# A change to a kernel

A Trainium2 kernel in Tile for eight cores. Each change is traced through the code before it is run; then its result is given, and at the end why.

## The inputs

From the reference program:

~~~python
kernel_name = 'mk_metaformer_d1_conv_nhwc512_r4_fe1062'
_drawn_inputs = setup_float32
def setup_float32(seed: int=0):
    np.random.seed(seed)
    _w = jnp.asarray
    def _rec_inputs():
        import jax
        import jax.numpy as jnp
        _gk = jax.random.key(0)
        x = -0.000125 + 0.9999 * jax.random.normal(jax.random.fold_in(_gk, 1), (16, 16, 16, 128), jnp.float32)
        return x
    x = _rec_inputs()
    def _L0_conv_setup():
        import jax, jax.numpy as jnp
        import numpy as np
        B, H, W, C = (16, 16, 16, 128)
        DIM, VDIM = (64, 64)
        key = jax.random.key(0)
        ks = jax.random.split(key, 5)
        s = 0.02
        return {'x': jax.random.normal(ks[0], (B, H, W, C), jnp.float32), 'Wq': jax.random.normal(ks[1], (C, DIM), jnp.float32) * s, 'bq': jnp.zeros((DIM,), jnp.float32), 'Wk': jax.random.normal(ks[2], (C, VDIM), jnp.float32) * s, 'bk': jnp.zeros((VDIM,), jnp.float32), 'Wv': jax.random.normal(ks[3], (C, VDIM), jnp.float32) * s, 'bv': jnp.zeros((VDIM,), jnp.float32), 'Wr': jax.random.normal(ks[4], (DIM, C), jnp.float32) * s, 'br': jnp.zeros((C,), jnp.float32)}
    _L0_conv_all = _L0_conv_setup()
    _L0_conv_in = {k: v for k, v in _L0_conv_all.items() if k in ('Wq', 'bq', 'Wk', 'bk', 'Wv', 'bv', 'Wr', 'br')}
    del _L0_conv_all
    def _L0_ffn_setup():
        import jax, jax.numpy as jnp
        import numpy as np
        NUM_EXPERTS = 8
        TOP_K = 2
        key = jax.random.key(0)
        ks = jax.random.split(key, 6)
        B, S, D, F, E = (2, 512, 128, 384, NUM_EXPERTS)
        scale = 0.02
        return {'x': jax.random.normal(ks[0], (B, S, D), dtype=jnp.float32), 'Wg': jax.random.normal(ks[1], (D, E), dtype=jnp.float32) * scale, 'W1': jax.random.normal(ks[2], (E, D, F), dtype=jnp.float32) * scale, 'W2': jax.random.normal(ks[3], (E, F, D), dtype=jnp.float32) * scale, 'W3': jax.random.normal(ks[4], (E, D, F), dtype=jnp.float32) * scale, 'b3': jax.random.normal(ks[5], (E, F), dtype=jnp.float32) * scale}
    _L0_ffn_all = _L0_ffn_setup()
    _L0_ffn_in = {k: v for k, v in _L0_ffn_all.items() if k in ('Wg', 'W1', 'W2', 'W3', 'b3')}
    del _L0_ffn_all
    return {'x': x, 'L0_conv_Wq': _L0_conv_in['Wq'], 'L0_conv_bq': _L0_conv_in['bq'], 'L0_conv_Wk': _L0_conv_in['Wk'], 'L0_conv_bk': _L0_conv_in['bk'], 'L0_conv_Wv': _L0_conv_in['Wv'], 'L0_conv_bv': _L0_conv_in['bv'], 'L0_conv_Wr': _L0_conv_in['Wr'], 'L0_conv_br': _L0_conv_in['br'], 'L0_ffn_Wg': _L0_ffn_in['Wg'], 'L0_ffn_W1': _L0_ffn_in['W1'], 'L0_ffn_W2': _L0_ffn_in['W2'], 'L0_ffn_W3': _L0_ffn_in['W3'], 'L0_ffn_b3': _L0_ffn_in['b3']}
def setup_float32(seed=0):
    import zlib
    import numpy as np
    out = dict(_drawn_inputs(seed))
    spreads = {'L0_conv_bq': (0.0, 0.8),
     'L0_conv_bk': (0.0, 0.8),
     'L0_conv_bv': (0.0, 0.8),
     'L0_conv_br': (0.0, 0.1)}
    factors = {'L0_conv_Wq': 8.0,
     'L0_conv_Wk': 8.0,
     'L0_conv_Wv': 8.0,
     'L0_conv_Wr': 8.0,
     'L0_ffn_Wg': 8.0,
     'L0_ffn_W1': 7.884,
     'L0_ffn_W2': 7.832,
     'L0_ffn_W3': 7.863,
     'L0_ffn_b3': 8.0}
    for name, (base, spread) in spreads.items():
        noise = np.random.default_rng([zlib.crc32(name.encode()), seed]).standard_normal(out[name].shape)
        drawn = base * np.exp(spread * noise) if base else spread * noise
        out[name] = jnp.asarray(drawn.astype(out[name].dtype))
    for name, factor in factors.items():
        out[name] = (out[name] * factor).astype(out[name].dtype)
    return out
def setup_inputs():
    return {k: jnp.asarray(v).astype(jnp.bfloat16) for k, v in setup_float32(0).items()}
~~~

## The kernel

This version passes the check below.

~~~python
import concourse.bass as bass
import concourse.tile as tile
from concourse import mybir
from concourse.masks import make_identity
BF = mybir.dt.bfloat16
F32 = mybir.dt.float32
ALU = mybir.AluOpType
ACTF = mybir.ActivationFunctionType
AX = mybir.AxisListType
NB = 2
TOK = 256
C = 128
DIM = 64
E = 8
F = 384
NF = 3
GC = 144
SENTINEL = 3.0e38
def input_shard_spec():
    return {"x": (("core_a", "core_b", "hbm"), None, None, None)}
def kernel(tc, ins, outs):
    nc = tc.nc
    out = outs[0]
    with (
        tc.sbuf_pool(name="const", bufs=1) as cp,
        tc.sbuf_pool(name="work", bufs=2) as wp,
        tc.sbuf_pool(name="moe", bufs=8) as mp,
        tc.psum_pool(name="acc", bufs=1) as accp,
        tc.psum_pool(name="hg", bufs=2) as hgp,
        tc.psum_pool(name="scr", bufs=1) as scp,
    ):
        x_sb = [cp.tile([128, 2, C], BF, name=f"x{b}") for b in range(NB)]
        wvk = cp.tile([128, 128], BF, name="wvk")
        wq = cp.tile([128, DIM], BF, name="wq")
        rw = cp.tile([DIM, GC], BF, name="rw")
        wg = cp.tile([128, E], BF, name="wg")
        bq = cp.tile([DIM, 1], BF, name="bq")
        br = cp.tile([128, 1], BF, name="br")
        w1 = cp.tile([128, E, F], BF, name="w1")
        w3n = cp.tile([E, F], BF, name="w3n")
        w3p = cp.tile([128, E, F], BF, name="w3p")
        w2 = cp.tile([128, E, NF, C], BF, name="w2")
        def load_x(b):
            nc.sync.dma_start(
                out=x_sb[b][:],
                in_=ins["x"][b].rearrange("h w c -> (h w) c").rearrange("(p j) c -> p j c" if b == 0 else "(j p) c -> p j c", j=2),
            )
        def load_w(dst, src, e0):
            nc.sync.dma_start(out=dst[:, e0:e0 + 4], in_=src[e0:e0 + 4].rearrange("e d f -> d e f"))
        def load_w2(e0):
            nc.sync.dma_start(out=w2[:, e0:e0 + 4, :, :],
                              in_=ins["L0_ffn_W2"][e0:e0 + 4].rearrange("e (p j) d -> p e j d", j=NF))
        load_x(0)
        nc.sync.dma_start(out=wq[:], in_=ins["L0_conv_Wq"][:, :])
        load_x(1)
        nc.sync.dma_start(out=rw[:, 0:128], in_=ins["L0_conv_Wr"][:, :])
        nc.sync.dma_start(out=wg[:], in_=ins["L0_ffn_Wg"][:, :])
        nc.sync.dma_start(out=wvk[:, 0:64], in_=ins["L0_conv_Wk"][:, :])
        nc.sync.dma_start(out=wvk[:, 64:128], in_=ins["L0_conv_Wv"][:, :])
        load_w(w3p, ins["L0_ffn_W3"], 0)
        def load_rest():
            load_w(w1, ins["L0_ffn_W1"], 4)
            load_w2(0)
            load_w2(4)
        def pair(shape, dt, name):
            return [cp.tile(shape, dt, name=f"{name}_{b}") for b in range(NB)]
        warm = cp.tile([1, 8], F32, name="warm")
        ident = cp.tile([128, 128], BF, name="ident")
        zero = cp.tile([128, 256], BF, name="zero")
        nhalf = cp.tile([128, 2], F32, name="nhalf")
        iw = cp.tile([128, 136], BF, name="iw")
        cent = cp.tile([128, 128], BF, name="cent")
        idh = cp.tile([128, 128], BF, name="idh")
        b127 = cp.tile([128, 1], F32, name="b127")
        s127 = cp.tile([128, 1], F32, name="s127")
        top = cp.tile([128, NB, 2, 8], F32, name="top")
        wglo = cp.tile([128, E], BF, name="wglo")
        wrT = cp.tile([128, DIM], BF, name="wrT")
        wqT = cp.tile([DIM, 128], BF, name="wqT")
        wqr = cp.tile([128, GC], BF, name="wqr")
        acc = [accp.tile([128, 2, 136], F32, name=f"acc{b}") for b in range(NB)]
        st = pair([128, 2, 9], F32, "st")
        mv = pair([128, 2, 2], F32, "mv")
        rs = pair([128, 2], F32, "rs")
        xn = pair([128, 2, C], BF, "xn")
        xnT = pair([128, TOK], BF, "xnT")
        xT = pair([128, TOK], BF, "xT")
        nm = pair([128, 1], F32, "nm")
        ex = pair([128, TOK], BF, "ex")
        sm = pair([128, 1], F32, "sm")
        rv = pair([128, 1], F32, "rv")
        kx = pair([128, 2, 64], BF, "kx")
        xq = pair([128, 2, GC], BF, "xq")
        vm = pair([64, TOK], BF, "vm")
        m_sb = pair([64, GC], BF, "m_sb")
        st2 = pair([128, 2, 9], F32, "st2")
        mv2 = pair([128, 2, 2], F32, "mv2")
        rs2 = pair([128, 2], F32, "rs2")
        xt = pair([128, 2, C], BF, "xt")
        xtT = pair([128, 2, 128], BF, "xtT")
        xt1 = pair([128, 2, 128], BF, "xt1")
        lg = pair([128, 2, 8], F32, "lg")
        m8 = pair([128, 2, 8], F32, "m8")
        half = pair([128, 2], F32, "half")
        rep = pair([128, 2, 8], F32, "rep")
        nb = pair([128, 2], F32, "nb")
        nmr = pair([128, 2], F32, "nmr")
        th = pair([128, 2, 8], F32, "th")
        mask = pair([128, 2, 8], F32, "mask")
        cw = pair([128, 2, 8], BF, "cw")
        cT = pair([8, 2, 128], BF, "cT")
        cb = pair([128, E, 2, 128], BF, "cb")
        xC = pair([128, E, 2, 128], BF, "xC")
        P = {}
        small = [nc.vector, nc.gpsimd]
        def scr(b, shape, dt, name):
            return scp.tile(shape, dt, name=name, tag=f"scr{b}")
        def rstd(r, var):
            nc.gpsimd.tensor_tensor(r, var, nhalf[:], op=ALU.pow)
        def set_eps(s, eps):
            nc.vector.memset(s[:, :, 6:8], 0.0)
            nc.vector.memset(s[:, :, 8:9], 128.0 * eps)
        def stats(b):
            for j in range(2):
                nc.vector.bn_stats(out=st[b][:, j, 0:6], in_=x_sb[b][:, j, :])
            for j in range(2):
                nc.vector.bn_aggr(out=mv[b][:, j, :], in_=st[b][:, j, :])
        def x_norm(b, j):
            nc.vector.tensor_scalar(xn[b][:, j, :], x_sb[b][:, j, :], mv[b][:, j, 0:1], rs[b][:, j:j + 1],
                                    op0=ALU.subtract, op1=ALU.mult)
        def x_transpose(b):
            pt = hgp.tile([128, 2, 128], BF, name="pt2", tag="ph")
            for j in range(2):
                nc.tensor.transpose(pt[:, j, :], x_sb[b][:, j, :], ident[:])
            nc.scalar.copy(xT[b][:], pt[:].rearrange("p j t -> p (j t)"))
        def xn_transpose(b):
            pt = P["pt", b] = scr(b, [128, 2, 128], BF, "pt")
            for j in range(2):
                nc.tensor.transpose(pt[:, j, :], xn[b][:, j, :], ident[:])
        def xnT_copy(b):
            nc.vector.tensor_copy(xnT[b][:], P["pt", b][:].rearrange("p j t -> p (j t)"))
        def kv(b):
            pk = P["pk", b] = scr(b, [128, 512], F32, "pk")
            nc.tensor.matmul(pk[:, 0:TOK], lhsT=wvk[:], rhs=xnT[b][:], start=True, stop=True)
        def kv_max(b):
            nc.vector.tensor_reduce(nm[b][:], P["pk", b][:, 0:TOK], axis=AX.X, op=ALU.max, negate=True)
        def kv_exp(b):
            nc.scalar.activation(out=ex[b][:], in_=P["pk", b][:, 0:TOK], func=ACTF.Exp, bias=nm[b][:], scale=1.0, accum_out=sm[b][:])
        def k_transpose(b):
            pt = P["pt3", b] = scr(b, [128, 2, 64], BF, "pt3")
            for j in range(2):
                nc.tensor.transpose(pt[:, j, :], ex[b][0:64, j * 128:(j + 1) * 128], ident[0:64, 0:64])
        def kx_copy(b):
            nc.vector.tensor_copy(kx[b][:], P["pt3", b][:])
        def kv_recip(b):
            nc.vector.reciprocal(rv[b][:], sm[b][:])
        def v_norm(b):
            small[b].tensor_scalar(vm[b][:], ex[b][64:128, :], rv[b][64:128, :], None, op0=ALU.mult)
        def q_mm(b):
            pq = P["pq", b]
            for j in range(2):
                nc.tensor.matmul(pq[:, j, :], lhsT=xnT[b][:, j * 128:(j + 1) * 128], rhs=wqr[:], start=False, stop=True, skip_group_check=True)
        def q_bias(b):
            pq = P["pq", b] = hgp.tile([128, 2, GC], F32, name="pq", tag="ph")
            nc.tensor.matmul(pq[:], lhsT=bq[:].to_broadcast([64, 128]), rhs=rw[:].unsqueeze(1).to_broadcast([64, 2, GC]),
                             start=True, stop=False, skip_group_check=True)
        def m_mm(b):
            pm = P["pm", b] = scr(b, [128, 512], F32, "pm")
            for j in range(2):
                nc.tensor.matmul(pm[0:64, 0:GC], lhsT=kx[b][:, j, :], rhs=xq[b][:, j, :], start=(j == 0), stop=(j == 1))
        def m_scale(b):
            if b == 0:
                nc.vector.tensor_scalar_mul(m_sb[b][:], P["pm", b][0:64, 0:GC], rv[b][0:64, :])
            else:
                nc.scalar.mul(m_sb[b][:], P["pm", b][0:64, 0:GC], rv[b][0:64, :])
        def acc_base(b):
            brb = br[:].to_broadcast([128, 128])
            kw = dict(stop=False, skip_group_check=True)
            nc.tensor.matmul(acc[b][:], lhsT=brb, rhs=iw[:].unsqueeze(1).to_broadcast([128, 2, 136]), start=True, **kw)
            nc.tensor.matmul(acc[b][:, :, 128:136], lhsT=brb, rhs=wglo[:].unsqueeze(1).to_broadcast([128, 2, 8]), start=False, **kw)
            for j in range(2):
                xTj = xT[b][:, j * 128:(j + 1) * 128]
                nc.tensor.matmul(acc[b][:, j, :], lhsT=xTj, rhs=iw[:], start=False, **kw)
                nc.tensor.matmul(acc[b][:, j, 128:136], lhsT=xTj, rhs=wglo[:], start=False, **kw)
        def acc_attn(b):
            for j in range(2):
                vj = vm[b][:, j * 128:(j + 1) * 128]
                nc.tensor.matmul(acc[b][:, j, :], lhsT=vj, rhs=m_sb[b][:, 0:136], start=False, stop=False, skip_group_check=True)
                nc.tensor.matmul(acc[b][:, j, 128:136], lhsT=vj, rhs=m_sb[b][:, 136:144], start=False, stop=True, skip_group_check=True)
        def prep_wg():
            ps = P["g0"] = hgp.tile([128, 512], F32, name="g0", tag="pg")
            nc.tensor.matmul(ps[:, 0:8], lhsT=cent[:], rhs=wg[:], start=True, stop=True)
        def prep_wg_copy():
            nc.vector.tensor_copy(iw[:, 128:136], P["g0"][:, 0:8])
            nc.vector.tensor_sub(wglo[:], P["g0"][:, 0:8], iw[:, 128:136])
        def prep_t():
            ps = hgp.tile([128, 512], BF, name="g2", tag="ph")
            nc.tensor.transpose(ps[0:64, 0:128], wq[:], ident[:])
            nc.scalar.copy(wqT[:], ps[0:64, 0:128])
        def prep_rt():
            ps = hgp.tile([128, 512], BF, name="g1", tag="ph")
            nc.tensor.transpose(ps[:, 0:64], rw[:, 0:128], ident[0:64, 0:64])
            nc.scalar.copy(wrT[:], ps[:, 0:64])
        def prep_rg():
            ps = hgp.tile([128, 512], F32, name="g3", tag="pg")
            nc.tensor.matmul(ps[0:64, 0:8], lhsT=wrT[:], rhs=iw[:, 128:136], start=True, stop=False)
            nc.tensor.matmul(ps[0:64, 0:8], lhsT=wrT[:], rhs=wglo[:], start=False, stop=True)
            P["rg"] = ps
        def prep_rg_copy():
            ps = P["rg"]
            nc.vector.tensor_copy(rw[:, 128:136], ps[0:64, 0:8])
            nc.vector.tensor_sub(rw[:, 136:144], ps[0:64, 0:8], rw[:, 128:136])
        def prep_qr():
            ps = P["qr"] = hgp.tile([128, 512], F32, name="g4", tag="ph")
            nc.tensor.matmul(ps[:, 0:GC], lhsT=wqT[:], rhs=rw[:], start=True, stop=True)
        def prep_qr_copy():
            nc.scalar.copy(wqr[:], P["qr"][:, 0:GC])
        w3neg = tc.dram_tile([E * F], BF, name="w3neg")
        def w3_neg():
            nc.scalar.mul(w3n[:], w3n[:], -1.0)
            nc.sync.dma_start(out=w3neg[:].rearrange("(p f) -> p f", p=E), in_=w3n[:])
            load_w(w3p, ins["L0_ffn_W3"], 4)
            load_w(w1, ins["L0_ffn_W1"], 0)
        def w3_fold(e0):
            n = 4 * F
            nc.gpsimd.dma_start(out=w3p[0:127, e0:e0 + 4, :].rearrange("p e f -> p (e f)"),
                                in_=w3neg[e0 * F:e0 * F + n].rearrange("(o f) -> o f", o=1).to_broadcast([127, n]),
                                accum_op=ALU.add)
        def w3_bias():
            nc.sync.dma_start(out=w3p[127:128, :, :], in_=ins["L0_ffn_b3"].rearrange("e f -> (e f)").rearrange("(o e f) -> o e f", o=1, e=E))
        def pe_keep_busy(n, w=256):
            for _ in range(n):
                nc.tensor.matmul(acc[1][:].rearrange("p j c -> p (j c)")[:, 0:w], lhsT=zero[:, 0:128], rhs=zero[:, 0:w], start=True, stop=True)
        def ln_stats(b):
            for j in range(2):
                nc.vector.bn_stats(out=st2[b][:, j, 0:6], in_=acc[b][:, j, 0:128])
            for j in range(2):
                nc.vector.bn_aggr(out=mv2[b][:, j, :], in_=st2[b][:, j, :])
            rstd(rs2[b][:], mv2[b][:, :, 1])
        def gate_lg(b):
            (nc.vector.tensor_copy if b == 0 else nc.scalar.copy)(lg[b][:], acc[b][:, :, 128:136])
        def gate_top(b):
            for j in range(2):
                nc.vector.max(out=m8[b][:, j, :], in_=lg[b][:, j, :])
            nc.vector.tensor_copy(top[:, b, :, 0:2], m8[b][:, :, 0:2])
            nc.vector.tensor_add(half[b][:], m8[b][:, :, 0], m8[b][:, :, 1])
            for j in range(2):
                nc.vector.match_replace(out=rep[b][:, j, :], in_to_replace=top[:, b, j, :], in_values=lg[b][:, j, :],
                                        imm_value=-SENTINEL)
        def gate_mask(b):
            nc.vector.tensor_tensor(mask[b][:], rep[b][:], lg[b][:], op=ALU.not_equal)
        def gate_bias(b):
            nc.vector.scalar_tensor_tensor(nb[b][:], in0=half[b][:], scalar=-0.5, in1=rs2[b][:], op0=ALU.mult, op1=ALU.mult)
        def ln_apply(b, j):
            nc.vector.tensor_scalar(xt[b][:, j, :], acc[b][:, j, 0:128], mv2[b][:, j, 0:1], rs2[b][:, j:j + 1],
                                    op0=ALU.subtract, op1=ALU.mult)
        def ln_bias(b):
            nc.vector.scalar_tensor_tensor(nmr[b][:], in0=mv2[b][:, :, 0], scalar=-1.0, in1=rs2[b][:], op0=ALU.mult, op1=ALU.mult)
        def ln_apply_act(b, j):
            nc.scalar.activation(out=xt[b][:, j, :], in_=acc[b][:, j, 0:128], func=ACTF.Identity,
                                 scale=rs2[b][:, j:j + 1], bias=nmr[b][:, j:j + 1])
        def xt_transpose_act(b):
            pt = scr(b, [128, 2, 128], BF, "pt4")
            for j in range(2):
                nc.tensor.transpose(pt[:, j, :], xt[b][:, j, :], ident[:])
            nc.scalar.copy(xtT[b][:], pt[:])
            nc.gpsimd.tensor_scalar(xt1[b][:], xtT[b][:], s127[:], b127[:], op0=ALU.mult, op1=ALU.add)
        def gate_tanh(b, js=(0, 1)):
            for j in js:
                nc.scalar.activation(out=th[b][:, j, :], in_=lg[b][:, j, :], func=ACTF.Tanh,
                                     scale=rs2[b][:, j:j + 1], bias=nb[b][:, j:j + 1])
        def xt_transpose(b, j):
            pt = P["pt4", b, j] = hgp.tile([128, 128], BF, name="pt4", tag="pg")
            nc.tensor.transpose(pt[:], xt[b][:, j, :], ident[:])
        def xtT_copy(b, j):
            nc.vector.tensor_copy(xtT[b][:, j, :], P["pt4", b, j][:])
        def xt1_copy(b, j):
            if j == 0:
                nc.scalar.activation(out=xt1[b][:, j, :], in_=P["pt4", b, j][:], func=ACTF.Identity, scale=s127[:], bias=b127[:])
            else:
                nc.gpsimd.tensor_scalar(xt1[b][:, j, :], xtT[b][:, j, :], s127[:], b127[:], op0=ALU.mult, op1=ALU.add)
        def gate_cw(b, j=slice(0, 2)):
            nc.vector.scalar_tensor_tensor(cw[b][:, j, :], in0=th[b][:, j, :], scalar=1.0, in1=mask[b][:, j, :], op0=ALU.add, op1=ALU.mult)
        def gate_cwT(b, js=(0, 1)):
            pt = P["pt5", b] = hgp.tile([128, 2, 128], BF, name="pt5", tag="pg") if b == 0 else scr(1, [128, 2, 128], BF, "pt5")
            for j in js:
                nc.tensor.transpose(pt[0:8, j, :], cw[b][:, j, :], ident[:])
        def gate_cT(b, j):
            if b == 0:
                nc.vector.tensor_scalar_mul(cT[b][:, j, :], P["pt5", b][0:8, j, :], 0.5)
            else:
                nc.scalar.mul(cT[b][:, j, :], P["pt5", b][0:8, j, :], 0.5)
        def bcast_pe(b, j, e0, n, t):
            pb = P["pb", b, j, e0] = scr(t, [128, n, 128], F32, "pb")
            for i in range(n):
                nc.tensor.matmul(pb[:, i, :], lhsT=cw[b][:, j, e0 + i:e0 + i + 1].to_broadcast([128, 128]), rhs=idh[:], start=True, stop=True)
        def xc_dve(b, j, e0, i0, n):
            nc.vector.tensor_mul(xC[b][:, e0 + i0:e0 + i0 + n, j, :], P["pb", b, j, e0][:, i0:i0 + n, :],
                                 xt1[b][:, j:j + 1, :].to_broadcast([128, n, 128]))
        def cb_act(b, j, e0, n):
            nc.scalar.copy(cb[b][:, e0:e0 + n, j, :], P["pb", b, j, e0][:])
        def xc_pool_j(b, j, e0, n):
            for e in range(e0, e0 + n):
                nc.gpsimd.tensor_mul(xC[b][:, e, j, :], xt1[b][:, j, :], cb[b][:, e, j, :])
        def bcast_dma(b, j0, e0):
            for e in range(e0, E):
                nc.sync.dma_start(out=cb[b][:, e, j0:, :], in_=cT[b][e:e + 1, j0:, :].unsqueeze(1).to_broadcast([1, 128, 2 - j0, 128]))
        def xc_pool(b, j0, e0):
            for e in range(e0, E):
                nc.gpsimd.tensor_mul(xC[b][:, e, j0:, :], xt1[b][:, j0:, :], cb[b][:, e, j0:, :])
        NU = E * NF // 4
        NT = 4 * NU
        acts = {}
        def unit(k):
            t, u = divmod(k, NU)
            return t // 2, t % 2, [divmod(4 * u + i, NF) for i in range(4)], u == NU - 1
        def moe_h(k, act=True):
            if k >= NT:
                return
            b, j, ef, _ = unit(k)
            ph = P["h", k] = hgp.tile([128, 4, 128], F32, name="ph", tag="ph")
            for i, (e, f) in enumerate(ef):
                nc.tensor.matmul(ph[:, i, :], lhsT=w1[:, e, f::NF], rhs=xtT[b][:, j, :], start=True, stop=True)
            if act:
                moe_s(k)
        def moe_s(k):
            s = P["s", k] = mp.tile([128, 4, 128], BF, name="s")
            nc.scalar.activation(out=s[:], in_=P["h", k][:], func=ACTF.Silu)
        def moe_g(k, act=True):
            if k >= NT:
                return
            b, j, ef, _ = unit(k)
            P["g", k] = []
            for i0, n, tag in ((0, 4, "pg"),) if k < NT - 1 else ((0, 2, "pg"), (2, 2, "ph")):
                pg = hgp.tile([128, 4, 128], F32, name="pg", tag=tag)
                for i in range(i0, i0 + n):
                    e, f = ef[i]
                    nc.tensor.matmul(pg[:, i, :], lhsT=w3p[:, e, f::NF], rhs=xC[b][:, e, j, :], start=True, stop=True)
                P["g", k].append((i0, n, pg))
            if act:
                moe_act(k)
        def moe_act(k):
            act = P["act", k] = mp.tile([128, 4, 128], BF, name="act")
            for i0, n, pg in P["g", k]:
                nc.vector.tensor_mul(act[:, i0:i0 + n, :], pg[:, i0:i0 + n, :], P["s", k][:, i0:i0 + n, :])
        def moe_o(k):
            if k < 0:
                return
            b, j, ef, last = unit(k)
            act = P["act", k]
            for i, (e, f) in enumerate(ef):
                nc.tensor.matmul(acc[b][:, j, 0:128], lhsT=act[:, i, :], rhs=w2[:, e, f, :],
                                 start=False, stop=(last and i == 3), skip_group_check=True)
        ET = mybir.EngineType
        with tc.manual_schedule(engines={ET.PE, ET.Activation, ET.DVE, ET.Pool, ET.SP}):
            nc.vector.memset(warm[:], 0.0)
            nc.scalar.activation(out=warm[:], in_=warm[:], func=ACTF.Exp)
            nc.vector.memset(zero[:], 0.0)
            nc.vector.memset(nhalf[:], -0.5)
            for b in range(NB):
                set_eps(st[b], 1e-6)
                set_eps(st2[b], 1e-5)
            nc.vector.memset(top[:], SENTINEL)
            make_identity(nc, ident[:])
            nc.gpsimd.dma_start(out=w3n[:], in_=ins["L0_ffn_W3"][:, 127, :])
            nc.gpsimd.dma_start(out=bq[:], in_=ins["L0_conv_bq"][:].rearrange("(p o) -> p o", o=1))
            pe_keep_busy(8)
            stats(0)
            rstd(rs[0][:], mv[0][:, :, 1])
            nc.gpsimd.dma_start(out=br[:], in_=ins["L0_conv_br"][:].rearrange("(p o) -> p o", o=1))
            x_transpose(0)
            nc.vector.tensor_copy(iw[:, 0:128], ident[:])
            nc.vector.tensor_scalar_mul(idh[:], ident[:], 0.5)
            nc.vector.tensor_scalar_add(cent[:], ident[:], -1.0 / 128.0)
            nc.vector.tensor_copy(b127[:], ident[:, 127:128])
            nc.vector.tensor_scalar(s127[:], ident[:, 127:128], -1.0, 1.0, op0=ALU.mult, op1=ALU.add)
            prep_t()
            pe_keep_busy(3)
            stats(1)
            w3_neg()
            x_transpose(1)
            prep_rt()
            prep_wg()
            pe_keep_busy(2)
            pe_keep_busy(1, 128)
            x_norm(0, 0)
            x_norm(0, 1)
            rstd(rs[1][:], mv[1][:, :, 1])
            w3_fold(0)
            w3_fold(4)
            w3_bias()
            load_rest()
            prep_wg_copy()
            xn_transpose(0)
            xnT_copy(0)
            prep_rg()
            prep_rg_copy()
            kv(0)
            pe_keep_busy(1, 128)
            prep_qr()
            pe_keep_busy(2)
            prep_qr_copy()
            q_bias(0)
            kv_max(0)
            kv_exp(0)
            x_norm(1, 0)
            q_mm(0)
            nc.scalar.copy(xq[0][:], P["pq", 0][:])
            k_transpose(0)
            acc_base(0)
            x_norm(1, 1)
            xn_transpose(1)
            nc.scalar.copy(xnT[1][:], P["pt", 1][:].rearrange("p j t -> p (j t)"))
            kx_copy(0)
            kv_recip(0)
            m_mm(0)
            q_bias(1)
            kv(1)
            q_mm(1)
            nc.scalar.copy(xq[1][:], P["pq", 1][:])
            v_norm(0)
            m_scale(0)
            kv_max(1)
            kv_exp(1)
            acc_attn(0)
            pe_keep_busy(4)
            k_transpose(1)
            nc.scalar.activation(out=warm[:], in_=ex[1][0:1, 0:8], func=ACTF.Silu)
            ln_stats(0)
            pe_keep_busy(6)
            acc_base(1)
            gate_lg(0)
            gate_top(0)
            gate_bias(0)
            gate_tanh(0)
            nc.scalar.copy(kx[1][:], P["pt3", 1][:])
            ln_apply(0, 0)
            ln_apply(0, 1)
            gate_mask(0)
            gate_cw(0, slice(0, 1))
            xt_transpose(0, 0)
            xtT_copy(0, 0)
            xt1_copy(0, 0)
            xt_transpose(0, 1)
            bcast_pe(0, 0, 0, 4, 0)
            gate_cw(0, slice(1, 2))
            xtT_copy(0, 1)
            kv_recip(1)
            v_norm(1)
            xt1_copy(0, 1)
            moe_h(0)
            xc_dve(0, 0, 0, 0, 2)
            moe_h(1, act=False)
            m_mm(1)
            m_scale(1)
            moe_s(1)
            xc_dve(0, 0, 0, 2, 2)
            moe_g(0, act=False)
            gate_cwT(0, (1,))
            gate_cT(0, 1)
            bcast_dma(0, 1, 0)
            moe_act(0)
            moe_h(2)
            bcast_pe(0, 0, 4, 4, 1)
            cb_act(0, 0, 4, 4)
            xc_pool_j(0, 0, 4, 2)
            acc_attn(1)
            ln_stats(1)
            gate_lg(1)
            xc_pool_j(0, 0, 6, 2)
            moe_g(1)
            gate_top(1)
            moe_h(3)
        tok = out.rearrange("b h w c -> (b h w) c").rearrange("(r t) c -> t r c", r=8)
        LO = [0, TOK, TOK + 128, TOK + 192]
        HI = LO[1:] + [2 * TOK]
        dests = [tok[0:TOK].rearrange("(p j) r c -> p r j c", j=2)]
        dests += [tok[LO[i]:HI[i]].rearrange("(q t) r c -> q r t c", t=2) for i in range(1, 4)]
        every = [cp.tile([(HI[i] - LO[i]) // 2, 8, 2, C], BF, name=f"every{i}") for i in range(4)]
        ys = [cp.tile([128, w], BF, name=f"y{i}") for i, w in enumerate((2 * C, C, C))]
        srcs = [ys[0][:], ys[1][:], ys[2][0:64, :], ys[2][64:128, :]]
        with tc.collective(replica_groups=[list(range(8))], shared_outs=[t[:] for t in every], sems=4) as cc:
            def send(i):
                cc.remote_dma_broadcast_einops(every[i][:], srcs[i], remote_sem=cc.sems[i],
                                                repeat="R p (j c) -> S p R j c" if i == 0 else "R (q t) c -> S q R t c",
                                                sizes={"j": 2} if i == 0 else {"t": 2})
            def store(i):
                cc.wait_inc(cc.sems[i], 16, acquire=[every[i][:]])
                (nc.scalar if i == 3 else nc.sync).dma_start(out=dests[i], in_=every[i][:])
            with tc.manual_schedule(engines={ET.PE, ET.Activation, ET.DVE, ET.Pool}):
                for k in range(NT):
                    if k != NT - 4:
                        moe_g(k + 2)
                    moe_h(k + 4)
                    if k == NT - 5:
                        moe_g(k + 3)
                    moe_o(k)
                    if k == 0:
                        xc_pool(0, 1, 0)
                        gate_bias(1)
                        gate_mask(1)
                        ln_bias(1)
                        gate_tanh(1, (0,))
                    elif k == 1:
                        gate_tanh(1, (1,))
                    elif k == 2:
                        gate_cw(1)
                    elif k == 3:
                        gate_cwT(1)
                        gate_cT(1, slice(0, 2))
                        bcast_dma(1, 0, 0)
                    elif k == 4:
                        ln_apply_act(1, 0)
                    elif k == 5:
                        ln_apply_act(1, 1)
                    elif k == 6:
                        xt_transpose_act(1)
                        xc_pool(1, 0, 0)
                    if k == 2 * NU - 1:
                        nc.scalar.copy(ys[0][:].rearrange("p (j c) -> p j c", j=2), acc[0][:, :, 0:128])
                        send(0)
                    elif k == 3 * NU - 1:
                        nc.scalar.copy(ys[1][:], acc[1][:, 0, 0:128])
                        send(1)
                    elif k == NT - 1:
                        nc.vector.tensor_copy(ys[2][:], acc[1][:, 1, 0:128])
                        send(2)
                        send(3)
            for i in range(4):
                store(i)
~~~

## The check

Each version is built for the chip and then run in the instruction-level simulator with its race detector on. The run must end, and the outputs must be finite and agree with the reference within bounds. A version can fail by a data race, a semaphore race, a deadlock, NaN or inf, wrong values, a read of memory that it has not written, or a refusal by the build. The simulator fills memory that was never written with NaN and refuses most reads of bytes that still belong to an earlier tile. Tile gives a tile its slot at its first write; tiles of one tag take their slots in the order in which the code first writes them, while other ready work may be reordered; a deadlock over slots is found when the kernel is built.

## Change 1, to the kernel above

~~~diff
--- before.py
+++ after.py
@@ -285,11 +285,8 @@
             pt = P["pt5", b] = hgp.tile([128, 2, 128], BF, name="pt5", tag="pg") if b == 0 else scr(1, [128, 2, 128], BF, "pt5")
             for j in js:
                 nc.tensor.transpose(pt[0:8, j, :], cw[b][:, j, :], ident[:])
-        def gate_cT(b, j):
-            if b == 0:
-                nc.vector.tensor_scalar_mul(cT[b][:, j, :], P["pt5", b][0:8, j, :], 0.5)
-            else:
-                nc.scalar.mul(cT[b][:, j, :], P["pt5", b][0:8, j, :], 0.5)
+        def gate_cT(b, j=slice(0, 2)):
+            nc.scalar.mul(cT[b][:, j, :], P["pt5", b][0:8, j, :], 0.5)
         def bcast_pe(b, j, e0, n, t):
             pb = P["pb", b, j, e0] = scr(t, [128, n, 128], F32, "pb")
             for i in range(n):
@@ -491,10 +488,12 @@
                 for k in range(NT):
                     if k != NT - 4:
                         moe_g(k + 2)
-                    moe_h(k + 4)
+                    moe_h(k + (4 if k < 2 else 5 if k < 3 else 6))
                     if k == NT - 5:
                         moe_g(k + 3)
                     moe_o(k)
+                    if k in (1, 2):
+                        moe_h(k + 5 + (k == 2))
                     if k == 0:
                         xc_pool(0, 1, 0)
                         gate_bias(1)
@@ -507,7 +506,7 @@
                         gate_cw(1)
                     elif k == 3:
                         gate_cwT(1)
-                        gate_cT(1, slice(0, 2))
+                        gate_cT(1)
                         bcast_dma(1, 0, 0)
                     elif k == 4:
                         ln_apply_act(1, 0)
~~~

### Trace

1. The diff, hunk by hunk.
   - `gate_cT`: the `b == 0` branch on VectorE (`tensor_scalar_mul`) goes. Both batches now use `nc.scalar.mul`, from `P["pt5", b]` in PSUM to `cT[b]` in SBUF. `j` gets the default `slice(0, 2)`.
   - Loop: `moe_h(k + 4)` becomes `moe_h(k + (4 if k < 2 else 5 if k < 3 else 6))`. It touches PSUM tag `ph` (2 slots), tag `s` (8 slots), and reads `w1` and `xtT[b]`.
   - Loop: after `moe_o(k)`, `moe_h(k + 5 + (k == 2))` for k of 1 and 2.
   - Loop at k == 3: `gate_cT(1)` in place of `gate_cT(1, slice(0, 2))`.

2. `gate_cT` for b = 0. The call `gate_cT(0, 1)` reads `P["pt5", 0][0:8, 1, :]`, which `gate_cwT(0, (1,))` writes just before. ScalarE may read bf16 in PSUM and write bf16 to SBUF, so operands and engine are legal. The instruction now stands on the ScalarE queue between `moe_s(1)` and the Silu of `moe_h(2)`. Its input needs `cw[0][:, 1, :]`, from `gate_cw(0, slice(1, 2))` on VectorE, earlier in the code.
   Can ScalarE stand still here for ever? The transpose on PE comes after `moe_g(0, act=False)`, whose inputs `xC[0][:, 0..1, 0]` come from `xc_dve(0, 0, 0, 0, 2)`, already issued on VectorE. Slot order in `pg`: `pt4` for j = 0, `pt4` for j = 1, `pg` of unit 0, then `pt5`. The slot of `pt5` is that of `pt4` j = 1, whose reader is `xtT_copy(0, 1)`: `xt1_copy(0, 1)` takes the GpSimd branch and reads SBUF. That copy is earlier on VectorE. No cycle; this closes. The reader `bcast_dma(0, 1, 0)` follows `gate_cT` in the code, so its dependence is tracked on the new writer too.

3. `gate_cT(1)` at k == 3. With the default, j is `slice(0, 2)`, the same value as the argument that was removed, and the b = 1 branch was ScalarE already. The bytes and the engine are identical.

4. Is each unit of `moe_h` issued once? NU = 8·3//4 = 6 and NT = 24. Before the loop: units 0, 1, 2, 3. In the loop:
   - k = 0: `moe_h(4)`.
   - k = 1: `moe_h(5)`, then after `moe_o(1)`, `moe_h(6)`.
   - k = 2: `moe_h(7)`, then `moe_h(2 + 5 + 1)` = `moe_h(8)`.
   - k = 3: `moe_h(9)`. k = 4: 10. k = 5: 11. k = 6: 12. k = 17: 23.
   - k ≥ 18: the argument is 24 or more and `if k >= NT: return` ends it.
   So 0 to 23 appear once each and in order; no unit is lost or repeated.

5. Do the slots hold the longer lead? At trip k the `s` tiles not yet consumed are those of units k+3 to k+6 after `moe_g(k + 2)` has taken its own: four of 8 slots. The `act` tag is unchanged, with consumption by `moe_o(k)`. On `ph`, unit k+6 takes the slot of unit k+4, whose only reader is the Silu of that unit, issued earlier on ScalarE. At k = 1 and 2 two units are issued in one trip, and each needs only the Silu of the unit two before. For the last unit, `moe_g(23)` puts its second half on `ph` at k = 21, after `moe_h(23)` at k = 17; the earlier slot was freed by Silus. No slot cycle here.

6. What does each earlier `moe_h` read? `rhs=xtT[b][:, j, :]`, with `unit(k)` giving t = k // 6, b = t // 2, j = t % 2.
   - Units 4 and 5: t = 0, `xtT[0]` j = 0, written by `xtT_copy(0, 0)` before the loop.
   - Units 6 to 11: t = 1, `xtT[0]` j = 1, written by `xtT_copy(0, 1)` before the loop. So `moe_h(6)` at k = 1 and `moe_h(8)` at k = 2 are covered.
   - Unit 12: t = 2, so b = 1, j = 0. It reads `xtT[1][:, 0, :]`.
   `w1` is filled by `load_w(w1, ..., 0)` and `load_w(w1, ..., 4)` well before.

7. Who writes `xtT[1]`, and when? The only writer is `nc.scalar.copy(xtT[b][:], pt[:])` in `xt_transpose_act(1)`. `xtT_copy` is called only with b = 0. The call stands at `elif k == 6: xt_transpose_act(1)`, which is below both the `moe_h(...)` line and `moe_o(k)` in the same trip.
   Trip k = 6 therefore traces: `moe_g(8)`, `moe_h(12)`, `moe_o(6)`, then `xt_transpose_act(1)`. The four matmuls of unit 12 name `xtT[1][:, 0, :]` before any instruction has written that tile.
   In the old loop `moe_h(12)` came at k = 8, two trips after the write. The lead of 6 moves it to k = 6, just above the write.

8. Could the dependence tracking repair this by ordering the matmuls behind the copy? Dependences follow the order in which the code issues accesses. A read that comes first gets no read-after-write edge; the later copy gets a write-after-read edge instead, so it would wait for the matmuls. The block is `tc.manual_schedule` with `ET.PE` in its engines, so PE keeps this order: unit 12, `moe_o(6)`, then the transposes of `pt4`. Nothing swaps them.
   Could older bytes be lying there? `xtT_1` is its own tile in pool `const` with `bufs=1`, its own name, and no earlier writer. A tile gets its slot at its first write, and at this read there has been none. The read is of memory never written.

9. Is it a deadlock instead? A wait cycle would require unit 12 to wait for the copy, but by step 8 no such edge arises. NaN would be the consequence if the matmuls ran on the filled memory, yet the read itself is met before its result reaches an output.

10. Remaining places. `moe_h(13)` at k = 7 to `moe_h(17)` at k = 11 stand after the write and find the bytes. `moe_g(12)` at k = 10 reads `xC[1]`, written by `xc_pool(1, 0, 0)` at k = 6; unchanged. The Silu of units 10 and 11 at k = 4 and 5 stands ahead of `ln_apply_act(1, 0)` and `ln_apply_act(1, 1)` on ScalarE, which is only a delay.

11. Weighing. The `gate_cT` move, the unit count and the slots all close. The single fault is at k = 6: unit 12 reads `xtT[1]` ahead of its only writer, on every schedule, because both the tracing order and the PE order are fixed. The forecast is a read of memory that was never written, with NaN as a less likely first report and a build-time deadlock over the unallocated slot less likely still.

Verdict before the run: it reads memory that it has not written, or goes out of bounds (chance of passing: 2 in 100).

### Result

The version read memory that it had not written, or went out of bounds.

~~~text
concourse.bass_interp.WorkerFailure: Worker process crashed during simulation: 1 (exit code 1), 2 (exit code 1), 3 (exit code 1), 4 (exit code 1), 5 (exit code 1), 6 (exit code 1), 7 (exit code 1), 8 (exit code 1)
Worker 1 raised RuntimeError: Attempt to read data for sbuf tensor xtT_1_185 (id: 69) accessed memory that's uninitialized
(The other workers' errors are in this exception's `raised`, and on stderr.)
~~~

## Trying a fix

Step 7 found it: the message's `xtT_1_185` is `xtT[1]`, read by `moe_h(12)` at k = 6 above its writer `xt_transpose_act(1)`. A repair must write it by the end of trip 5. Moving the writer keeps the lead of 6; delaying unit 12 to a later trip would not.

~~~diff
--- before.py
+++ after.py
@@ -513,6 +513,6 @@
                     elif k == 5:
                         ln_apply_act(1, 1)
+                        xt_transpose_act(1)
                     elif k == 6:
-                        xt_transpose_act(1)
                         xc_pool(1, 0, 0)
                     if k == 2 * NU - 1:
~~~

At k = 5 both halves of `xt[1]` are issued before the transposes, and the copy to `xtT[1]` now precedes `moe_h(12)`. The `scr1` slot was last held by `pt5`, whose reader `gate_cT(1)` stands at k = 3. PE waits for ScalarE, which waits only for work already issued, so no cycle appears. A hidden fault elsewhere is the small remaining risk. Chance of passing: 92 in 100.

The patched version passed the check.

The run confirms the cause and cures the fault with the lead of 6 kept; the patched version was not run on a chip. "A repair must write it by the end of trip 5" is too strict: writing it above `moe_h` in trip 6, or issuing unit 12 below the copy, would do too. Given up: `moe_g(8)`, `moe_h(12)` and `moe_o(6)` no longer stand on PE between `ln_apply_act(1, 1)` and the transposes that need it. No run tested the `gate_cT` hunk alone.

## Why change 1 failed

The deciding rule is that of Tile's dependence tracking: a read traced before the write cannot wait for it, and under `manual_schedule` PE keeps the written order. Before the change the lead of 4 kept batch 1's first unit below the copy; a lead of 5, at k = 7, would have done so too.

A chip's result would be harmed too (not run): the matmuls of unit 12 would multiply whatever bytes lay there, and the Silu result would reach `acc[1]`.

The trace in hindsight. The forecast was right, by the real cause, and step 7 decided it. The counts of steps 4 and 5 hold: NU = 6, NT = 24; units 5 and 6 at k = 1, 7 and 8 at k = 2, then 9 to 12 at k = 3 to 6, and 23 at k = 17, each once; at most four `s` tiles waiting of 8.

The result settles step 9's doubt: the build made a program, and the simulator stopped at the read itself, with no deadlock and no NaN reported first. The new `gate_cT(0, 1)` on ScalarE, closed in step 2, is unchanged in the patched version, which passed. Step 8 relied on Tile's dependence tracking, which both results agree with.

To carry over. When a software-pipelined loop's lead is lengthened, find the first trip in which the advanced stage crosses into the next batch, and check that this batch's operand is written above that call, not lower in the same trip.
